# A change to a kernel

A Trainium2 kernel in Tile for eight cores. Each change is traced through the code before it is run; then its result is given, and at the end why.

## The inputs

From the reference program:

~~~python
kernel_name = 'mk_xattn_seq_d2_seqx_r2_90470f'
~~~

The reference program's inputs, by name, type and shape, before any split over the cores:

~~~text
x: bfloat16 [1, 4096, 512]
ctx_1024: bfloat16 [1, 3202, 512]
L0_xattn_W_q: bfloat16 [512, 128]
L0_xattn_W_k: bfloat16 [512, 128]
L0_xattn_W_v: bfloat16 [512, 128]
L0_xattn_W_o: bfloat16 [128, 512]
L0_xattn_w1: bfloat16 [512, 512]
L0_xattn_b1: bfloat16 [512]
L0_xattn_w2: bfloat16 [512, 512]
L0_xattn_b2: bfloat16 [512]
L1_xattn_Wq: bfloat16 [512, 512]
L1_xattn_Wkv: bfloat16 [1024, 512]
L1_xattn_Wo: bfloat16 [512, 512]
L1_xattn_bo: bfloat16 [512]
L1_xattn_ln_q_g: bfloat16 [512]
L1_xattn_ln_q_b: bfloat16 [512]
L1_xattn_ln_kv_g: bfloat16 [512]
L1_xattn_ln_kv_b: bfloat16 [512]
L1_xattn_W1: bfloat16 [2048, 512]
L1_xattn_b1: bfloat16 [2048]
L1_xattn_W2: bfloat16 [512, 2048]
L1_xattn_b2: bfloat16 [512]
~~~

## The kernel

This version passes the check below.

~~~python
import ml_dtypes
import numpy as np
from concourse import mybir
import concourse.bass as bass
A = mybir.AluOpType
F = mybir.ActivationFunctionType
dt = mybir.dt
BF, F32 = dt.bfloat16, dt.float32
GROUPS = [list(range(8))]
def input_shard_spec():
    e = ("core_a", "core_b", "hbm")
    return {
        "x": (None, e, None),
        "L1_xattn_Wkv": (e, None),
        "L0_xattn_w1": (e, None),
        "L0_xattn_w2": (e, None),
        "L1_xattn_Wq": (e, None),
        "L1_xattn_Wo": (e, None),
        "L1_xattn_W1": (e, None),
        "L1_xattn_W2": (None, e),
    }
def _consts():
    p = np.arange(128)
    c = {}
    c["ident"] = np.eye(128)
    c["even"] = ((p // 16) % 2 == 0)[:, None]
    c["odd"] = ((p // 16) % 2 == 1)[:, None]
    c["m0"] = p[:, None] // 16 == np.arange(8)[None, :]
    c["m1"] = np.stack(
        [(np.arange(16)[None, :] // 4 == g) & (p[:, None] // 32 == np.arange(16)[None, :] % 4) for g in range(4)], 1
    ).reshape(128, 64)
    c["vm"] = p[:, None] // 2 == np.arange(16)[None, :]
    c["sel"] = p[:, None] % 32 == np.arange(4)[None, :]
    h = np.arange(8).repeat(2)[None, :]
    c["st0"] = p[:, None] == 32 * (h // 2) + h % 2
    h = np.arange(16).repeat(2)[None, :]
    c["st1"] = p[:, None] == 32 * (h % 4) + h // 4
    off, cols, n = {}, [], 0
    for k, v in c.items():
        off[k] = (n, n + v.shape[1])
        n += v.shape[1]
        cols.append(v.astype(np.float32))
    return np.concatenate(cols, 1).astype(ml_dtypes.bfloat16), off
def kernel(tc, ins, outs):
    nc = tc.nc
    V, S, G, T = nc.vector, nc.scalar, nc.gpsimd, nc.tensor
    carr, coff = _consts()
    ctab = nc.inline_tensor(carr, name="const_table")
    pid = nc.sync.partition_id()
    stack = []
    def pool(**kw):
        c = tc.psum_pool(**kw) if kw.pop("psum", False) else tc.sbuf_pool(**kw)
        p = c.__enter__()
        stack.append(c)
        return p
    def close():
        stack.pop().__exit__(None, None, None)
    kp = pool(name="keep", bufs=1)
    ptp = pool(name="pp", bufs=4)
    tp = pool(name="t4", bufs=1)
    sp = pool(name="ps", bufs=2, psum=True)
    ap_ = pool(name="pa", bufs=1, psum=True)
    mp = pool(name="pm", bufs=1, psum=True)
    gp0 = pool(name="gat0", bufs=1)
    gp = pool(name="gat1", bufs=1)
    early = pool(name="early", bufs=1)
    ctx, x = ins["ctx_1024"], ins["x"]
    c_own = early.tile([128, 4, 512], BF, name="c_own")
    nc.sync.dma_start(
        out=c_own[:, 0:3, :], in_=ctx[0, bass.ds(pid * 384, 384), :].rearrange("(t p) d -> p t d", p=128)
    )
    cst = kp.tile([128, carr.shape[1]], BF, name="cst")
    S.dma_start(out=cst[:], in_=ctab[:, :])
    cs = lambda k: cst[:, coff[k][0] : coff[k][1]]
    ident = cs("ident")
    w0 = kp.tile([128, 3, 4, 128], BF, name="w0")
    x0 = kp.tile([128, 4, 512], BF, name="x0")
    xload = lambda q: q.dma_start(out=x0[:], in_=x[0, :, :].rearrange("(t p) d -> p t d", p=128))
    ld = lambda q, i, k: q.dma_start(
        out=w0[:, i, :, :], in_=ins["L0_xattn_" + k][:, :].rearrange("(t p) o -> p t o", p=128)
    )
    xload(S)
    nc.sync.dma_start(out=c_own[:, 3, :], in_=ctx[0, 3072:3200, :])
    ld(nc.sync, 0, "W_k")
    c_tail = kp.tile([2, 512], BF, name="c_tail")
    nc.sync.dma_start(out=c_tail[:], in_=ctx[0, 3200:3202, :])
    ld(nc.sync, 2, "W_q")
    ld(nc.sync, 1, "W_v")
    wkvN = early.tile([128, 512], BF, name="wkvN")
    nc.sync.dma_start(out=wkvN[:], in_=ins["L1_xattn_Wkv"][:, :])
    w4N = early.tile([64, 4, 512], BF, name="w4N")
    for i, k in enumerate(("L0_xattn_w1", "L0_xattn_w2", "L1_xattn_Wq", "L1_xattn_Wo")):
        nc.sync.dma_start(out=w4N[:, i, :], in_=ins[k][:, :])
    W1N = early.tile([128, 2, 512], BF, name="W1N")
    nc.sync.dma_start(out=W1N[:], in_=ins["L1_xattn_W1"][:, :].rearrange("(t p) d -> p t d", p=128))
    W2N = early.tile([128, 4, 256], BF, name="W2N")
    nc.sync.dma_start(out=W2N[:], in_=ins["L1_xattn_W2"][:, :].rearrange("(t p) d -> p t d", p=128))
    vecs = kp.tile([36, 128], BF, name="vecs")
    r = 0
    voff = {}
    for k in ("L1_xattn_b1", "L1_xattn_ln_kv_g", "L1_xattn_ln_kv_b", "L1_xattn_ln_q_g", "L1_xattn_ln_q_b", "L0_xattn_b1"):
        n = ins[k].shape[0] // 128
        nc.sync.dma_start(out=vecs[r : r + n, :], in_=ins[k][:].rearrange("(t p) -> t p", p=128))
        voff[k] = r
        r += n
    rows = kp.tile([1, 3, 512], BF, name="rows")
    for i, k in enumerate(("L0_xattn_b2", "L1_xattn_bo", "L1_xattn_b2")):
        nc.sync.dma_start(out=rows[:, i, :], in_=ins[k][None, :])
    V.tensor_scalar(rows[:, 2, :], rows[:, 2, :], 2.0, None, op0=A.mult)
    wo0 = kp.tile([128, 512], BF, name="wo0")
    nc.sync.dma_start(out=wo0[:], in_=ins["L0_xattn_W_o"][:, :])
    ones = kp.tile([128, 128], BF, name="ones")
    V.memset(ones[:], 1.0)
    neghalf = kp.tile([128, 4], F32, name="neghalf")
    V.memset(neghalf[:], -0.5)
    def ptile(dtype=F32):
        v = mp.tile([128, 512], F32, name="m", tag="m")[:]
        return v if dtype == F32 else v.bitcast(dtype)
    vec = kp.tile([128, 36], F32, name="vec")
    vv = lambda k, i: vec[:, voff[k] + i : voff[k] + i + 1]
    copy = V.tensor_copy
    def rows_T(src, n, fin):
        for i in range(0, 4, 2):
            p = ptile(BF)
            for j in range(2):
                for t in range(n):
                    o = (j * n + t) * 128
                    T.transpose(p[:, o : o + 128], src[:, t, (i + j) * 128 : (i + j + 1) * 128], ident)
                if n == 4 and j == 0:
                    yield 430
            fin(i, p[:, 0 : 2 * n * 128].rearrange("p (j c) -> p j c", j=2))
            yield -215 * n if n < 4 else -430
    def idle(n):
        for _ in range(n):
            yield None
    def chain(*gens):
        for g in gens:
            yield from g
    def run(gen):
        for _ in gen:
            pass
    def bcast(dst, src):
        with tc.collective(replica_groups=GROUPS, shared_outs=[dst], sems=1) as cc:
            (rv,) = cc.sems
            inc = cc.remote_dma_broadcast_einops(dst, src, remote_sem=rv, repeat="R p f -> S p R f")
            cc.wait_inc(rv, inc, acquire=[dst])
    def big():
        t = sp.tile([128, 3, 512], F32, name="s", tag="s")
        return t[:].rearrange("p a b -> p (a b)")
    acc_now = [ap_.tile([128, 512], F32, name="acc", tag="acc")]
    V.memset(acc_now[0][:], 0.0)
    def warm(cols, dst=None):
        while cols > 30:
            T.matmul(
                acc_now[0][:, 272:512] if dst is None else dst, zz[:, 0:128], zz[:], start=dst is not None, stop=False,
                skip_group_check=True,
            )
            cols -= 240
    zz = kp.tile([128, 240], BF, name="zz")
    V.memset(zz[:], 0.0)
    cT = early.tile([128, 4, 514], BF, name="cT", tag="cT")
    L0N = 384 + 3 * 136
    own0 = kp.tile([128, L0N], BF, name="own0")
    rem0 = kp.tile([128, 128 + 136], BF, name="rem0")
    kt0 = kp.tile([128, 2], BF, name="kt0")
    xT = early.tile([128, 4, 512], BF, name="xT", tag="xT")
    qe = kp.tile([128, 2, 512], BF, name="qe")
    mk = kp.tile([128, 2], F32, name="mk")
    gat0 = gp0.tile([128, 8, L0N], BF, name="gat0")
    kb0 = kp.tile([128, 8, 2], BF, name="kb0")
    vb0 = kp.tile([16, 2, 4, 17], BF, name="vb0")
    rep = kp.tile([128, 4, 16, 2], BF, name="rep")
    reph = kp.tile([128, 4, 16, 2], BF, name="reph")
    vm = cs("vm")
    wkvO = early.tile([128, 512], BF, name="wkvO")
    wkvG = early.tile([128, 8, 512], BF, name="wkvG")
    wkG = lambda g, i: wkvG[:, g, i * 128 : (i + 1) * 128]
    wvG = lambda i: wkvG[:, 4:8, i * 128 : (i + 1) * 128]
    ov = own0[:, 384:].rearrange("p (t h d) -> p t h d", t=3, d=17)
    rv_ = rem0[:, 128:264].rearrange("p (h d) -> p h d", d=17)
    V.memset(ov[:, :, :, 16:17], 1.0)
    V.memset(rv_[:, :, 16:17], 1.0)
    def ln_parts(src, np_, n, nm, dst):
        st = kp.tile([128, n, 6], F32, name=nm + "st", tag=nm + "st")
        mv = kp.tile([128, n, 2], F32, name=nm + "mv", tag=nm + "mv")
        rs = kp.tile([128, n], F32, name=nm + "rs", tag=nm + "rs")
        def stats(t):
            V.bn_stats(st[:np_, t, :], src[:np_, t, :])
            V.bn_aggr(mv[:np_, t, :], st[:np_, t, :])
        def rstd():
            V.tensor_scalar(rs[:np_, :], mv[:np_, :, 1], 1e-5, None, op0=A.add)
            G.tensor_tensor(rs[:np_, :], rs[:np_, :], neghalf[:np_, 0:n], op=A.pow)
        def norm(dst=dst):
            for t in range(n):
                V.tensor_scalar(
                    dst[:np_, t, :], src[:np_, t, :], mv[:np_, t, 0:1], rs[:np_, t : t + 1], op0=A.subtract, op1=A.mult
                )
        return stats, rstd, norm
    def ln(src, np_, n, nm, dst):
        stats, rstd, norm = ln_parts(src, np_, n, nm, dst)
        for t in range(n):
            stats(t)
        rstd()
        norm()
    def startT(src, dst, pa, pb, order):
        for i0, p, cp in ((2, pa, copy), (0, pb, S.copy)):
            for i in range(2):
                for t in order:
                    T.transpose(
                        p[:, i * 512 + t * 128 : i * 512 + (t + 1) * 128], src[:, t, (i0 + i) * 128 : (i0 + i + 1) * 128], ident
                    )
            cp(dst[:, i0 : i0 + 2, 0:512], p[:, 0:1024].rearrange("p (i c) -> p i c", i=2))
    def tail0_cT():
        p = ptile(BF)
        for i in range(4):
            T.transpose(p[:, i * 2 : i * 2 + 2], c_tail[:, i * 128 : (i + 1) * 128], ident[0:2, 0:2])
        copy(cT[:, :, 512:514], p[:, 0:8].rearrange("p (i c) -> p i c", c=2))
        copy(rep[:], cT[:, :, 512:514].unsqueeze(2).to_broadcast([128, 4, 16, 2]))
    def tail0():
        p = ptile()
        for i in range(4):
            T.matmul(p[:, 256:258], w0[:, 0, i, :], cT[:, i, 512:514], start=(i == 0), stop=(i == 3), skip_group_check=True)
        for i in range(4):
            T.matmul(p[0:16, 0:128], rep[:, i, 0:8, :], w0[:, 1, i, :], start=False, stop=(i == 3), skip_group_check=True)
        def evac():
            copy(kt0[:], p[:, 256:258])
            V.tensor_tensor(
                kb0[:], kt0[:].unsqueeze(1).to_broadcast([128, 8, 2]), cs("m0").unsqueeze(2).to_broadcast([128, 8, 2]), op=A.mult
            )
            vm0 = vm[0:16, 0:8].rearrange("p (g e) -> p e g", e=2)
            pv0 = p[0:16, 0:128].rearrange("p (g e d) -> p e g d", e=2, d=16)
            for e in range(2):
                V.tensor_tensor(vb0[:, e, :, 0:16], pv0[:, e], vm0[:, e].unsqueeze(2).to_broadcast([16, 4, 16]), op=A.mult)
                copy(vb0[:, e, :, 16], vm0[:, e])
        return evac
    xh_ = []
    xht = kp.tile([2, 1, 512], BF, name="xht")
    def start():
        warmup = kp.tile([1, 1], F32, name="warmup")
        V.memset(warmup[:], 0.0)
        S.activation(warmup[:], warmup[:], F.Exp)
        copy(mk[:, 0:1], cs("even"))
        copy(mk[:, 1:2], cs("odd"))
        stats, rstd, norm = ln_parts(c_own, 128, 4, "cx", None)
        stats2, rstd2, norm2 = ln_parts(c_tail[:].rearrange("p (t d) -> p t d", t=1), 2, 1, "cy", xht)
        warm(240 * 16)
        startT(x0, xT, big().bitcast(BF), big().bitcast(BF), (0, 1, 2, 3))
        pc = ap_.tile([128, 512], F32, name="acc", tag="acc")[:].bitcast(BF)
        startT(c_own, cT, ptile(BF), pc, (3, 0, 1, 2))
        stats(3)
        stats(0)
        p = big()
        warm(960, p[:, 1024:1264])
        for i in (2, 3, 0, 1):
            T.matmul(p[:, 0:512], w0[:, 0, i, :], cT[:, i, 0:512], start=(i == 2), stop=(i == 1))
        copy(own0[:, 0:384], p[:, 0:384])
        copy(rem0[:, 0:128], p[:, 384:512])
        tail0_cT()
        pq = big()
        for i in (2, 3, 0, 1):
            T.matmul(pq[:, 0:512], w0[:, 2, i, :], xT[:, i, :], start=(i == 2), stop=(i == 1))
        masked = lambda lo, hi: [
            V.tensor_scalar(qe[:, e, lo:hi], pq[:, lo:hi], mk[:, e : e + 1], None, op0=A.mult) for e in range(2)
        ]
        masked(0, 256)
        masked(256, 512)
        warm(960, pc.bitcast(F32)[:, 272:512])
        def tails():
            tail0()()
            p = ap_.tile([128, 512], F32, name="acc", tag="acc")[:]
            for t in (3, 0, 1, 2):
                for i in range(4):
                    T.matmul(
                        p[:, t * 128 : (t + 1) * 128], cT[:, i, t * 128 : (t + 1) * 128], w0[:, 1, i, :],
                        start=(t == 3 and i == 0), stop=(i == 3), skip_group_check=True,
                    )
            pv_ = p[:, 0:512].rearrange("p (t h d) -> p t h d", t=4, d=16)
            copy(ov[:, :, :, 0:16], pv_[:, 0:3])
            copy(rv_[:, :, 0:16], pv_[:, 3])
            with tc.collective(replica_groups=GROUPS, shared_outs=[gat0[:]], sems=2) as cc:
                sk, sv = cc.sems
                ik = cc.remote_dma_broadcast_einops(gat0[:, :, 0:384], own0[:, 0:384], remote_sem=sk, repeat="R p f -> S p R f")
                iv = cc.remote_dma_broadcast_einops(gat0[:, :, 384:], own0[:, 384:], remote_sem=sv, repeat="R p f -> S p R f")
                cc.wait_inc(sk, ik, acquire=[gat0[:, :, 0:384]])
                cc.wait_inc(sv, iv, acquire=[gat0[:, :, 384:]])
        def norms():
            acc_now[0] = ap_.tile([128, 512], F32, name="acc", tag="acc")
            warm(240, acc_now[0][:, 272:512])
            stats(1)
            stats(2)
            stats2(0)
            rstd()
            rstd2()
            run(wshard_kv())
            xh_.append(early.tile([128, 4, 512], BF, name="xh", tag="xT"))
            norm(xh_[0])
            norm2()
        return {0: tails, 1: norms}
    w4O = kp.tile([128, 4, 4, 64], BF, name="w4O")
    w4G = kp.tile([128, 8, 1024], BF, name="w4G")
    w4C = kp.tile([128, 2, 4, 512], BF, name="w4C")
    w4L = lambda k, i, o: w4C[:, k // 2, i, o * 128 : (o + 1) * 128]
    w4R = lambda k, i: w4G[:, :, k * 256 + i * 64 : k * 256 + (i + 1) * 64]
    WO = kp.tile([128, 2048], BF, name="WO")
    def wshard_kv():
        p = ptile(BF)
        for i in range(4):
            T.transpose(p[:, i * 128 : (i + 1) * 128], wkvN[:, i * 128 : (i + 1) * 128], ident)
        copy(wkvO[:], p[:, 0:512])
        bcast(wkvG[:], wkvO[:])
        yield -430
    def wshards():
        p = ptile(BF)
        T.transpose(p[:, 0:36], vecs[:], ident[0:36, 0:36])
        copy(vec[:], p[:, 0:36])
        yield -50
        p = ptile(BF)
        for k in range(4):
            for i in range(4):
                o = k * 256 + i * 64
                T.transpose(p[:, o : o + 64], w4N[:, k, i * 128 : (i + 1) * 128], ident[0:64, 0:64])
        copy(w4O[:], p[:, 0:1024].rearrange("p (k i o) -> p k i o", k=4, i=4))
        bcast(w4G[:], w4O[:].rearrange("p k i o -> p (k i o)"))
        yield -900
    def wshards2():
        for h in range(2):
            p = ptile(BF)
            for a in range(2):
                for b in range(4):
                    src = W1N[:, a, b * 128 : (b + 1) * 128] if h == 0 else W2N[:, b, a * 128 : (a + 1) * 128]
                    T.transpose(p[:, (a * 4 + b) * 128 : (a * 4 + b + 1) * 128], src, ident)
                if a == 0:
                    yield 430
            copy(WO[:, h * 1024 : (h + 1) * 1024], p[:, 0:1024])
            yield -430
    L1N = 4 * 384 + 3 * 528
    rem1 = kp.tile([128, 4 * 128 + 528], BF, name="rem1")
    gat1 = gp.tile([128, 8, L1N], BF, name="gat1")
    kb1 = kp.tile([128, 4, 16, 2], BF, name="kb1")
    vb1 = kp.tile([32, 16, 33], BF, name="vb1")
    kt1 = kp.tile([128, 4, 2], BF, name="kt1")
    def affine(dst, i0, p, g, b):
        for j in range(2):
            V.tensor_scalar(dst[:, i0 + j], p[:, j], vv(g, i0 + j), vv(b, i0 + j), op0=A.mult, op1=A.add)
    hT_ = []
    def l1_kv():
        hT = early.tile([128, 4, 514], BF, name="hT", tag="cT")
        hT_.append(hT)
        own1 = early.tile([128, L1N], BF, name="own1")
        kvg, kvb = "L1_xattn_ln_kv_g", "L1_xattn_ln_kv_b"
        yield from rows_T(xh_[0], 4, lambda i, p: affine(hT[:, :, 0:512], i, p, kvg, kvb))
        p = ptile(BF)
        for i in range(4):
            T.transpose(p[:, i * 2 : i * 2 + 2], xht[:, 0, i * 128 : (i + 1) * 128], ident[0:2, 0:2])
        for i in range(4):
            V.tensor_scalar(hT[:, i, 512:514], p[:, i * 2 : i * 2 + 2], vv(kvg, i), vv(kvb, i), op0=A.mult, op1=A.add)
        yield -200
        for g in range(4):
            p = ptile()
            for i in range(4):
                T.matmul(p, wkG(g, i), hT[:, i, 0:512], start=(i == 0), stop=(i == 3))
                if i < 3:
                    yield 427
            copy(own1[:, g * 384 : (g + 1) * 384], p[:, 0:384])
            copy(rem1[:, g * 128 : (g + 1) * 128], p[:, 384:512])
            yield -427
        for t in range(4):
            p = ptile()
            for i in range(4):
                T.matmul(p, hT[:, i, t * 128 : (t + 1) * 128], wvG(i), start=(i == 0), stop=(i == 3))
                if i < 3:
                    yield 427
            d = (own1[:, 1536 + t * 528 : 1536 + (t + 1) * 528] if t < 3 else rem1[:, 512:1040]).rearrange("p (h d) -> p h d", d=33)
            copy(d[:, :, 0:32], p.rearrange("p (h d) -> p h d", d=32))
            V.memset(d[:, :, 32:33], 1.0)
            if t == 2:
                bcast(gat1[:], own1[:])
            yield -427
    def l1_tail():
        hT = hT_[0]
        p = ptile()
        for g in range(4):
            for i in range(4):
                T.matmul(
                    p[:, 2 * g : 2 * g + 2], wkG(g, i), hT[:, i, 512:514],
                    start=(g == 0 and i == 0), stop=(i == 3), skip_group_check=True,
                )
        copy(kt1[:].rearrange("p g k -> p (g k)"), p[:, 0:8])
        yield -450
        for g in range(4):
            V.tensor_tensor(
                kb1[:, g], kt1[:, g].unsqueeze(1).to_broadcast([128, 16, 2]),
                cs("m1")[:, g * 16 : (g + 1) * 16].unsqueeze(2).to_broadcast([128, 16, 2]), op=A.mult,
            )
        copy(reph[:], hT[:, :, 512:514].unsqueeze(2).to_broadcast([128, 4, 16, 2]))
        yield -1
        p = ptile()
        for i in range(4):
            T.matmul(p[0:32, 0:512], reph[:, i, :, :], wvG(i), start=(i == 0), stop=(i == 3))
            if i < 3:
                yield 427
        V.tensor_tensor(
            vb1[:, :, 0:32], p[0:32, 0:512].rearrange("p (h d) -> p h d", d=32),
            vm[0:32, :].unsqueeze(2).to_broadcast([32, 16, 32]), op=A.mult,
        )
        copy(vb1[:, :, 32], vm[0:32, :])
        yield -1
    def w4copies():
        for k in range(2):
            copy(
                w4C[:, k].rearrange("p i (r o) -> p r i o", r=8),
                w4G[:, :, k * 512 : k * 512 + 256].rearrange("p r (i o) -> p r i o", i=4),
            )
            yield -1
    sel = kp.tile([128, 4, 128], BF, name="sel")
    def row_max(ng, qn, qf, kall, ktail, _):
        mT = tp.tile([128, 256], BF, name="mT", tag="f0", bufs=1)
        for qt in range(qn // 128):
            mc = tp.tile([128, 128], BF, name="mc", tag="o0T", bufs=2)
            V.memset(mc[:], 0.0)
            for g in range(ng):
                for j in range(4):
                    q = qf(g, j)[:, qt * 128 : (qt + 1) * 128]
                    part = ptp.tile([128, 4], F32, name="part", tag="part", bufs=2)
                    for c in range(3):
                        st = sp.tile([128, 3, 512], F32, name="s", tag="s")
                        for b in range(3):
                            if c * 3 + b < 8:
                                T.matmul(st[:, b, 0:384], q, kall(c * 3 + b, g, j), start=True, stop=True)
                        nb = 3 if c < 2 else 2
                        V.tensor_reduce(part[:, c : c + 1], st[:, 0:nb, 0:384], axis=mybir.AxisListType.XY, op=A.max)
                        if c == 2:
                            T.matmul(st[:, 2, 0:128], q, ktail(g, j)[0], start=True, stop=True)
                            T.matmul(st[:, 2, 128:130], q, ktail(g, j)[1], start=True, stop=True)
                            V.tensor_reduce(part[:, 3:4], st[:, 2, 0:130], axis=mybir.AxisListType.X, op=A.max)
                    V.tensor_reduce(
                        mc[:, 32 * j + g : 32 * j + g + 1], part[:], axis=mybir.AxisListType.X, op=A.max, negate=True
                    )
            p = ptile(BF)
            T.transpose(p[:, 0:128], mc[:], ident)
            copy(mT[:, qt * 128 : (qt + 1) * 128], p[:, 0:128])
        return mT
    pend = []
    def drain(n):
        while len(pend) > n:
            f, a = pend.pop(0)
            f(*a)
    def attention(ng, qn, scale, kf, qf, vf, tail_q, tail_k, ntail, acc_init, acc_out, dv, misc, rate, skip, burst, dense, fin, fill, rcs, mx, done=lambda g: None, limit=800, final=False, hooks={}):
        ptl = ptp.tile([32, 256], BF, name="ptl", tag="ptl", bufs=2)
        Pr = ptp.tile([128, 4, 512], BF, name="Pr", tag="Pr", bufs=1)
        mT = row_max(ng, qn, qf, *mx) if mx else None
        def qk(out, kt, g, j):
            T.matmul(out, kf(kt, g, j), qf(g, j), start=True, stop=not mx)
            if mx:
                T.matmul(out, sel[32 * j : 32 * j + 32, g], mT[32 * j : 32 * j + 32, 0:qn], start=False, stop=True)
        accs = {}
        w = 4 * (dv + 1)
        nq = qn // 128
        nk = 512 // qn
        last = 24 // nk * 4 - 1
        def start_group(g):
            a = accs[g] = ap_.tile([128, 512], F32, name="acc", tag="acc")
            acc_now[0] = a
            for qt in range(nq):
                T.matmul(
                    a[:, qt * w : (qt + 1) * w], ptl[0:ntail, qt * 128 : (qt + 1) * 128], acc_init(g),
                    start=(qt == 0), stop=False, skip_group_check=True,
                )
            for j in range(4):
                pv1(g, j, Pr[:, j, g * qn : (g + 1) * qn], vf(24, g, j), False)
        def pv1(g, j, P, vap, stop):
            for qt in range(nq):
                o = qt * w + j * (dv + 1)
                T.matmul(
                    accs[g][:, o : o + dv + 1], P[:, qt * 128 : (qt + 1) * 128], vap,
                    start=False, stop=stop, skip_group_check=True,
                )
        def end_group(g):
            c = accs[g][:, 0 : nq * w].rearrange("p (q h d) -> p q h d", q=nq, d=dv + 1)
            if not (final and g == ng - 1):
                cc = ptp.tile([128, 2, 4, dv + 1], F32, name="accs", tag="accs", bufs=2)
                copy(cc[:, 0:nq], c)
                c = cc
            rc = rcs(g)
            done(g)
            V.reciprocal(rc, c[:, 0:nq, :, dv])
            for qt in range(nq):
                V.tensor_tensor(
                    acc_out(g, qt), c[:, qt, :, 0:dv], rc[:, qt].unsqueeze(2).to_broadcast([128, 4, dv]), op=A.mult
                )
        def pv(ch, P):
            for b, (g, u, j) in enumerate(ch):
                if g not in accs:
                    start_group(g)
                fin = u == last
                for n in range(nk):
                    pv1(g, j, P[:, b, n * qn : (n + 1) * qn], vf((u // 4) * nk + n, g, j), fin and n == nk - 1)
                if fin:
                    end_group(g)
        credit = burst
        used = 0
        units = [(g, u, u % 4) for g in range(ng) for u in range(last + 1)]
        chunks = [None, None] + [units[i : i + 3] for i in range(0, len(units), 3)]
        for ci, ch in enumerate(chunks):
            st = sp.tile([128, 3, 512], F32, name="s", tag="s")
            if ci < 2:
                js = (0, 1, 2) if ci == 0 else (3,)
                for g in range(ng):
                    for b, j in enumerate(js):
                        qk(st[:, b, g * qn : (g + 1) * qn], 24, g, j)
                if ci == 1:
                    for n, (kk, qq) in enumerate(zip(tail_k, tail_q)):
                        T.matmul(st[0:ntail, 1, 0:qn], kk, qq, start=(n == 0), stop=(n == len(tail_k) - 1 and not mx))
                    if mx:
                        T.matmul(st[0:ntail, 1, 0:qn], mx[2], mT[:, 0:qn], start=False, stop=True)
                    S.activation(ptl[0:ntail, 0:qn], st[0:ntail, 1, 0:qn], F.Exp, scale=scale)
                S.activation(
                    Pr[:, js[0] : js[-1] + 1, 0 : ng * qn], st[:, 0 : len(js), 0 : ng * qn], F.Exp, scale=scale
                )
            else:
                for n in range(nk):
                    for b, (g, u, j) in enumerate(ch):
                        qk(st[:, b, n * qn : (n + 1) * qn], (u // 4) * nk + n, g, j)
                P = ptp.tile([128, 3, 512], BF, name="P", tag="P")
                S.activation(P[:], st[:], F.Exp, scale=scale)
                pend.append((pv, (ch, P)))
            if ci in hooks:
                hooks[ci]()
            if dense and (ci > 1 or not hooks):
                if final and ci >= len(chunks) - 6:
                    warm(900 - used)
                elif ci < 6:
                    warm(1500 if ci == 0 else 1000 if ci == 1 else (1300 if hooks else 750) - 0.8 * used)
                else:
                    warm(dense - 0.8 * used)
            if ci >= 2:
                drain(2)
            used = 0
            if ci >= skip:
                credit = min(credit + rate, limit + 500)
                while credit > 0 and used < limit:
                    c = next(misc, -1)
                    if c is None or c == -1:
                        c = next(fill, -1)
                        while c is not None and c > 0:
                            used += c
                            c = next(fill, -1)
                        if c is None or c == -1:
                            break
                    used += abs(c)
                    credit -= abs(c)
                    if c < 0:
                        break
            if fin and ci == len(chunks) - 3:
                run(misc)
    v0 = lambda kt, e, g: (
        (gat0[:, kt // 3, 384 + (kt % 3) * 136 : 384 + (kt % 3 + 1) * 136] if kt < 24 else rem0[:, 128:264])
        .rearrange("p (g e d) -> p g e d", e=2, d=17)[:, g, e, :]
    )
    k0 = lambda kt, g: (
        gat0[32 * g : 32 * g + 32, kt // 3, (kt % 3) * 128 : (kt % 3 + 1) * 128] if kt < 24 else rem0[32 * g : 32 * g + 32, 0:128]
    )
    o0 = kp.tile([128, 4, 4, 2, 16], BF, name="o0")
    kb0f = kb0[:].rearrange("p h k -> p (h k)")
    def attn0(hf, misc, rate, skip, burst=0, fin=False, fill=iter(()), slow=False, hooks={}):
        q = lambda e, lo, hi: qe[lo:hi, e, hf * 256 : (hf + 1) * 256]
        attention(
            2, 256, 0.25, lambda kt, e, g: k0(kt, g), lambda e, g: q(e, 32 * g, 32 * g + 32), v0,
            [q(0, 0, 128), q(1, 0, 128)], [kb0f, kb0f], 16,
            lambda e: vb0[:, e, :, :].rearrange("p g d -> p (g d)"), lambda e, qt: o0[:, 2 * hf + qt, :, e, :], 16,
            misc, rate, skip, burst, 0 if slow else 700, fin, fill, lambda e: rcAll[:, hf * 16 + e * 8 : hf * 16 + e * 8 + 8].rearrange("p (q h) -> p q h", q=2),
            slow and (
                lambda r, e, g: gat0[32 * g : 32 * g + 32, r, 0:384],
                lambda e, g: (rem0[32 * g : 32 * g + 32, 0:128], kt0[32 * g : 32 * g + 32, :]),
                cs("st0"),
            ),
            hooks=hooks, limit=850,
        )
    def bias_row(i, p):
        T.matmul(p, ones[0:1, :], rows[:, i, :], start=False, stop=True)
    t4 = lambda shape, nm, b=2: tp.tile(shape, BF, name=nm, tag=nm, bufs=b)
    x1 = x2 = x3 = x0
    q1 = kp.tile([128, 4, 512], BF, name="q1")
    def mm4(p, lhs, rhs, bias=None):
        for i in range(4):
            T.matmul(p, lhs(i), rhs(i), start=(i == 0), stop=(i == 3 and bias is None))
            if i < 3:
                yield 427
        if bias is not None:
            bias_row(bias, p)
    def mid(hf):
        hs = slice(2 * hf, 2 * hf + 2)
        o0T = t4([128, 256], "o0T")
        p = ptile(BF)
        for t in range(2):
            T.transpose(p[:, t * 128 : (t + 1) * 128], o0[:, 2 * hf + t].rearrange("p g e d -> p (g e d)"), ident)
        copy(o0T[:], p[:, 0:256])
        yield -214
        yield None
        for t in range(2):
            p = ptile()
            T.matmul(p, o0T[:, t * 128 : (t + 1) * 128], wo0[:], start=True, stop=True)
            V.tensor_tensor(x1[:, 2 * hf + t, :], p, x0[:, 2 * hf + t, :], op=A.add)
            yield -427
        yield None
        x1T = t4([128, 4, 256], "xT")
        yield from rows_T(x1[:, hs], 2, lambda i, p: copy(x1T[:, i : i + 2, :], p))
        f0 = t4([128, 4, 256], "f0", 1)
        for o in range(0, 4, 2):
            p = ptile()
            for j in range(2):
                for i in range(4):
                    T.matmul(
                        p[:, j * 256 : (j + 1) * 256], w4L(0, i, o + j), x1T[:, i, :],
                        start=(j == 0 and i == 0), stop=(i == 3), skip_group_check=True,
                    )
                    if i % 2 and not (i == 3 and j == 1):
                        yield 427
            for j in range(2):
                V.tensor_scalar(f0[:, o + j, :], p[:, j * 256 : (j + 1) * 256], vv("L0_xattn_b1", o + j), 0.0, op0=A.add, op1=A.max)
            yield -427
        for t in range(2):
            p = ptile()
            yield from mm4(p, lambda i: f0[:, i, t * 128 : (t + 1) * 128], lambda i: w4R(1, i), 0)
            V.tensor_tensor(x2[:, 2 * hf + t, :], p, x1[:, 2 * hf + t, :], op=A.add)
            yield -850
        xh2 = t4([128, 2, 512], "xh2", 1)
        ln(x2[:, hs], 128, 2, "q%d" % hf, xh2)
        yield from idle(5)
        h2T = t4([128, 4, 256], "xT")
        yield from rows_T(xh2, 2, lambda i, p: affine(h2T, i, p, "L1_xattn_ln_q_g", "L1_xattn_ln_q_b"))
        for g in range(0, 4, 2):
            p = ptile()
            for j in range(2):
                for i in range(4):
                    T.matmul(
                        p[:, j * 256 : (j + 1) * 256], w4L(2, i, g + j), h2T[:, i, :],
                        start=(j == 0 and i == 0), stop=(i == 3), skip_group_check=True,
                    )
                    if i % 2 and not (i == 3 and j == 1):
                        yield 427
            copy(q1[:, g : g + 2, hf * 256 : (hf + 1) * 256], p.rearrange("p (j c) -> p j c", j=2))
            yield -427
    v1 = lambda kt, h: (
        gat1[:, kt // 3, 1536 + (kt % 3) * 528 + h * 33 : 1536 + (kt % 3) * 528 + (h + 1) * 33]
        if kt < 24 else rem1[:, 512 + h * 33 : 512 + (h + 1) * 33]
    )
    k1 = lambda kt, g, j: (
        gat1[32 * j : 32 * j + 32, kt // 3, g * 384 + (kt % 3) * 128 : g * 384 + (kt % 3 + 1) * 128]
        if kt < 24 else rem1[32 * j : 32 * j + 32, g * 128 : (g + 1) * 128]
    )
    o1, ended = {}, set()
    rcAll = kp.tile([128, 96], F32, name="rcAll")
    def attn1(qi, misc, rate, skip, burst=0, slow=False):
        o1[qi] = tp.tile([128, 1, 16, 32], BF, name="o1", tag="o1", bufs=2)
        q = lambda g, lo, hi: q1[lo:hi, g, qi * 128 : (qi + 1) * 128]
        attention(
            4, 128, 32.0**-0.5, k1, lambda g, j: q(g, 32 * j, 32 * j + 32), lambda kt, g, j: v1(kt, 4 * g + j),
            [q(g, 0, 128) for g in range(4)], [kb1[:, g].rearrange("p h k -> p (h k)") for g in range(4)], 32,
            lambda g: vb1[:, 4 * g : 4 * g + 4, :].rearrange("p h d -> p (h d)"),
            lambda g, qt: o1[qi][:, 0, 4 * g : 4 * g + 4, :], 32, misc, rate, skip, burst, 0 if slow else 500, qi == 0,
            iter(()), lambda g: rcAll[:, 32 + qi * 16 + g * 4 : 36 + qi * 16 + g * 4].rearrange("p (q h) -> p q h", q=1),
            slow and (
                lambda r, g, j: gat1[32 * j : 32 * j + 32, r, g * 384 : (g + 1) * 384],
                lambda g, j: (rem1[32 * j : 32 * j + 32, g * 128 : (g + 1) * 128], kt1[32 * j : 32 * j + 32, g, :]),
                cs("st1"),
            ),
            lambda g: ended.add((qi, g)), 900, qi == 3,
        )
    def up_bias(p, o):
        T.matmul(
            p, vecs[0:16, :], ident[0:16, o : o + 4].unsqueeze(2).to_broadcast([16, 4, 128]), start=True, stop=False,
            skip_group_check=True,
        )
    def silu2(f, p):
        e = tp.tile([128, 512], F32, name="sg", tag="sg", bufs=2)
        S.activation(e[:], p, F.Tanh, scale=0.5)
        yield -427
        V.scalar_tensor_tensor(f, e[:], 1.0, p, op0=A.add, op1=A.mult)
    def residual(y, p, x):
        V.scalar_tensor_tensor(y, p, 0.5, x, op0=A.mult, op1=A.add)
    def store(q, qi, r0, r1, lo, hi, src):
        q.dma_start(
            out=outs[0][0].rearrange("(r t p) d -> t p r d", p=128, t=4)[qi, :, r0:r1, lo:hi], in_=src
        )
    def post(qi):
        one = slice(qi, qi + 1)
        o1T = t4([128, 4, 128], "yT")
        yield from rows_T(o1[qi][:].rearrange("p t h d -> p t (h d)"), 1, lambda i, p: copy(o1T[:, i : i + 2, :], p))
        p = ptile()
        yield from mm4(p, lambda i: o1T[:, i, :], lambda i: w4R(3, i), 1)
        V.tensor_tensor(x3[:, qi, :], p, x2[:, qi, :], op=A.add)
        yield -850
        yield None
        x3T = t4([128, 4, 128], "yT")
        yield from rows_T(x3[:, one], 1, lambda i, p: copy(x3T[:, i : i + 2, :], p))
        f1 = t4([128, 16, 128], "f1", 1)
        for o in range(0, 16, 4):
            p = ptile()
            up_bias(p, o)
            for j in range(4):
                yield 427
                for i in range(4):
                    T.matmul(
                        p[:, j * 128 : (j + 1) * 128], W1L(i, o + j), x3T[:, i, :],
                        start=False, stop=(i == 3), skip_group_check=True,
                    )
            yield from silu2(f1[:, o : o + 4, :].rearrange("p j q -> p (j q)"), p)
            yield None
        y = t4([128, 512], "y")
        p = ptile()
        for i in range(16):
            T.matmul(p, f1[:, i, :], W2R(i), start=(i == 0), stop=False)
            yield 427
        bias_row(2, p)
        residual(y[:], p, x3[:, qi, :])
        yield -427
        yg = late["p"].tile([128, 8, 512], BF, name="yg", tag="yg")
        bcast(yg[:], y[:])
        for r in range(0, 8, 4):
            store(nc.sync, qi, r, r + 4, 0, 512, yg[:, r : r + 4, :])
        yield None
    last = {}
    def woL(i, r):
        return w4G[:, r, 768 + i * 64 : 768 + (i + 1) * 64]
    def wo_T(p, i, o1T, stop):
        for r in range(8):
            T.matmul(
                p[64 * (r % 2) : 64 * (r % 2) + 64, (r // 2) * 128 : (r // 2 + 1) * 128], woL(i, r), o1T[:, i, :],
                start=False, stop=stop, skip_group_check=True,
            )
    def pre(qi):
        o1T = last["o1T"] = t4([128, 4, 128], "yT")
        while (qi, 2) not in ended:
            yield None
        p = ptile(BF)
        for g in range(3):
            T.transpose(p[:, g * 128 : (g + 1) * 128], o1[qi][:, 0, 4 * g : 4 * g + 4, :].rearrange("p h d -> p (h d)"), ident)
        copy(o1T[:, 0:3, :], p[:, 0:384].rearrange("p (g q) -> p g q", g=3))
        yield -320
        p = last["x3T"] = ptile()
        for t in range(4):
            T.matmul(
                p[:, t * 128 : (t + 1) * 128], x2[:, qi, t * 128 : (t + 1) * 128], ident, start=(t == 0), stop=False,
                skip_group_check=True,
            )
        for t in range(4):
            T.matmul(
                p[:, t * 128 : (t + 1) * 128], rows[:, 1, t * 128 : (t + 1) * 128], ones[0:1, :], start=False, stop=False,
                skip_group_check=True,
            )
        yield 850
        for g in range(3):
            wo_T(p, g, o1T, False)
            yield 850
    def post_last(qi, side):
        o1T, p3 = last["o1T"], last["x3T"]
        acc = lambda: ap_.tile([128, 512], F32, name="acc", tag="acc")[:]
        bA = big()
        up = [bA[:, 0:512], None, None, big()[:, 0:512]]
        spare = bA[:, 1024:1264]
        warm(240, spare)
        pt = acc().bitcast(BF)
        T.transpose(pt[:, 0:128], o1[qi][:, 0, 12:16, :].rearrange("p h d -> p (h d)"), ident)
        copy(o1T[:, 3, :], pt[:, 0:128])
        warm(720, spare)
        wo_T(p3, 3, o1T, True)
        x3T = t4([128, 4, 128], "yT")
        copy(x3T[:, 0:2, :], p3[:, 0:256].rearrange("p (i q) -> p i q", i=2))
        S.copy(x3T[:, 2:4, :], p3[:, 256:512].rearrange("p (i q) -> p i q", i=2))
        warm(720, spare)
        up[2] = acc()
        f1 = t4([128, 16, 128], "f1", 1)
        for n in (0, 2, 3, 1):
            if n == 1:
                up[1] = ptile()
            up_bias(up[n], 4 * n)
            for i in range(4):
                for j in range(4):
                    T.matmul(
                        up[n][:, j * 128 : (j + 1) * 128], W1L(i, 4 * n + j), x3T[:, i, :],
                        start=False, stop=(i == 3), skip_group_check=True,
                    )
            run(silu2(f1[:, 4 * n : 4 * n + 4, :].rearrange("p j q -> p (j q)"), up[n]))
            if n == 2:
                bC = big()
                px = bC[:, 0:512].bitcast(BF)[:, 0:512]
                for i in range(4):
                    T.transpose(px[:, i * 128 : (i + 1) * 128], x3T[:, i, :], ident)
                copy(x3[:, qi, :], px)
                count = side(bC[:, 512:1024])
                next(count)
            if n == 3:
                run(count)
        y = t4([128, 512], "y")
        yg = late["p"].tile([128, 2, 8, 256], BF, name="yg", tag="yg")
        ps = [bC[:, 1024:1536], acc()]
        cols = [slice(h * 256, (h + 1) * 256) for h in range(2)]
        for n, part in enumerate(((0, 1, 2, 3, 8, 9, 10, 11, 12, 13, 14, 15), (4, 5, 6, 7))):
            for h in range(2):
                for i in part:
                    T.matmul(ps[h][:, 0:256], f1[:, i, :], W2R(i)[:, cols[h]], start=(i == 0), stop=False)
                if n:
                    T.matmul(ps[h][:, 0:256], ones[0:1, :], rows[:, 2, cols[h]], start=False, stop=True)
                    residual(y[:, cols[h]], ps[h][:, 0:256], x3[:, qi, cols[h]])
        with tc.collective(replica_groups=GROUPS, shared_outs=[yg[:]], sems=2) as cc:
            inc = [
                cc.remote_dma_broadcast_einops(yg[:, h], y[:, cols[h]], remote_sem=cc.sems[h], repeat="R p f -> S p R f")
                for h in range(2)
            ]
            for h in range(2):
                cc.wait_inc(cc.sems[h], inc[h], acquire=[yg[:, h]])
        for h in range(2):
            for n, r in enumerate(range(0, 8, 4)):
                store((nc.sync, nc.scalar)[n], qi, r, r + 4, h * 256, (h + 1) * 256, yg[:, h, r : r + 4, :])
    eng = {mybir.EngineType.PE, mybir.EngineType.Activation, mybir.EngineType.DVE}
    none = iter(())
    late = {}
    def tolate():
        close()
        late["p"] = pool(name="late", bufs=1, reuse_waits="tile")
        late["W"] = late["p"].tile([128, 8, 2048], BF, name="WG")
        bcast(late["W"][:], WO[:])
        yield None
    W1L = lambda i, o: late["W"][:, o // 2, (o % 2) * 512 + i * 128 : (o % 2) * 512 + (i + 1) * 128]
    W2R = lambda i: late["W"][:, i // 2, 1024 + (i % 2) * 512 : 1024 + (i % 2 + 1) * 512]
    flag = kp.tile([1, 1], mybir.dt.int32, name="flag")
    def guard(p):
        ok = tp.tile([128, 96], F32, name="ok", tag="sg", bufs=2)
        V.tensor_scalar(ok[:], rcAll[:], 1e-15, None, op0=A.is_ge)
        V.scalar_tensor_tensor(ok[:], rcAll[:], 1e15, ok[:], op0=A.is_le, op1=A.mult)
        cnt = kp.tile([128, 1], BF, name="cnt")
        with nc.allow_low_precision("counts up to 96"):
            V.tensor_reduce(cnt[:], ok[:], axis=mybir.AxisListType.X, op=A.add)
        yield
        T.matmul(p[:, 0:1], ones[:], cnt[:], start=True, stop=True)
        bad = kp.tile([128, 16], BF, name="bad")
        V.tensor_scalar(bad[:], p[:, 0:1].to_broadcast([128, 16]), 128.0 * 96.0, None, op0=A.not_equal)
        bads = kp.tile([128, 8, 16], BF, name="bads")
        bcast(bads[:], bad[:])
        V.tensor_reduce(flag[:], bads[0:1], axis=mybir.AxisListType.XY, op=A.max)
    with tc.manual_schedule(engines=eng):
        hooks = start()
        m = chain(wshards(), l1_kv())
        f = chain(wshards2(), w4copies(), l1_tail())
        attn0(0, m, 850.0, 5, 0.0, False, f, hooks=hooks)
        m = chain(m, mid(0), f, tolate())
        attn0(1, m, 850.0, 4, 0.0, True, f)
        attn1(0, mid(1), 700.0, 4, 0.0)
        m = none
        for qi in (1, 2, 3):
            m = chain(m, post(qi - 1))
            if qi == 3:
                m = chain(m, pre(3))
            attn1(qi, m, 850.0, 4, 0.0)
        drain(0)
        run(m)
        post_last(3, guard)
    redo = nc.values_load(flag[0:1, 0:1], min_val=0, max_val=1)
    with tc.If(redo != 0):
        xload(nc.sync)
        copy(sel[:], cs("sel").unsqueeze(2).to_broadcast([128, 4, 128]))
        for hf in range(2):
            attn0(hf, none, 0.0, 99, slow=True)
            drain(0)
            run(mid(hf))
        for qi in range(4):
            attn1(qi, none, 0.0, 99, slow=True)
            drain(0)
            run(post(qi))
    while stack:
        close()
~~~

## The check

Each version is built for the chip and then run in the instruction-level simulator with its race detector on. The run must end, and the outputs must be finite and agree with the reference within bounds. A version can fail by a data race, a semaphore race, a deadlock, NaN or inf, wrong values, a read of memory that it has not written, or a refusal by the build. The simulator fills memory that was never written with NaN and refuses most reads of bytes that still belong to an earlier tile. Tile gives a tile its slot at its first write; tiles of one tag take their slots in the order in which the code first writes them, while other ready work may be reordered; a deadlock over slots is found when the kernel is built.

## Change 1, to the kernel above

~~~diff
--- before.py
+++ after.py
@@ -210,29 +210,20 @@
                         p[:, i * 512 + t * 128 : i * 512 + (t + 1) * 128], src[:, t, (i0 + i) * 128 : (i0 + i + 1) * 128], ident
                     )
             cp(dst[:, i0 : i0 + 2, 0:512], p[:, 0:1024].rearrange("p (i c) -> p i c", i=2))
-    def tail0_cT():
-        p = ptile(BF)
+    def tail0_cT(p):
         for i in range(4):
             T.transpose(p[:, i * 2 : i * 2 + 2], c_tail[:, i * 128 : (i + 1) * 128], ident[0:2, 0:2])
         copy(cT[:, :, 512:514], p[:, 0:8].rearrange("p (i c) -> p i c", c=2))
         copy(rep[:], cT[:, :, 512:514].unsqueeze(2).to_broadcast([128, 4, 16, 2]))
-    def tail0():
+    def tail0_v():
         p = ptile()
         for i in range(4):
-            T.matmul(p[:, 256:258], w0[:, 0, i, :], cT[:, i, 512:514], start=(i == 0), stop=(i == 3), skip_group_check=True)
-        for i in range(4):
-            T.matmul(p[0:16, 0:128], rep[:, i, 0:8, :], w0[:, 1, i, :], start=False, stop=(i == 3), skip_group_check=True)
-        def evac():
-            copy(kt0[:], p[:, 256:258])
-            V.tensor_tensor(
-                kb0[:], kt0[:].unsqueeze(1).to_broadcast([128, 8, 2]), cs("m0").unsqueeze(2).to_broadcast([128, 8, 2]), op=A.mult
-            )
-            vm0 = vm[0:16, 0:8].rearrange("p (g e) -> p e g", e=2)
-            pv0 = p[0:16, 0:128].rearrange("p (g e d) -> p e g d", e=2, d=16)
-            for e in range(2):
-                V.tensor_tensor(vb0[:, e, :, 0:16], pv0[:, e], vm0[:, e].unsqueeze(2).to_broadcast([16, 4, 16]), op=A.mult)
-                copy(vb0[:, e, :, 16], vm0[:, e])
-        return evac
+            T.matmul(p[0:16, 0:128], rep[:, i, 0:8, :], w0[:, 1, i, :], start=(i == 0), stop=(i == 3))
+        vm0 = vm[0:16, 0:8].rearrange("p (g e) -> p e g", e=2)
+        pv0 = p[0:16, 0:128].rearrange("p (g e d) -> p e g d", e=2, d=16)
+        for e in range(2):
+            V.tensor_tensor(vb0[:, e, :, 0:16], pv0[:, e], vm0[:, e].unsqueeze(2).to_broadcast([16, 4, 16]), op=A.mult)
+            copy(vb0[:, e, :, 16], vm0[:, e])
     xh_ = []
     xht = kp.tile([2, 1, 512], BF, name="xht")
     def start():
@@ -245,29 +236,33 @@
         stats2, rstd2, norm2 = ln_parts(c_tail[:].rearrange("p (t d) -> p t d", t=1), 2, 1, "cy", xht)
         warm(240 * 16)
         startT(x0, xT, big().bitcast(BF), big().bitcast(BF), (0, 1, 2, 3))
-        pc = ap_.tile([128, 512], F32, name="acc", tag="acc")[:].bitcast(BF)
-        startT(c_own, cT, ptile(BF), pc, (3, 0, 1, 2))
+        acc_now[0] = ap_.tile([128, 512], F32, name="acc", tag="acc")
+        startT(c_own, cT, ptile(BF), acc_now[0][:].bitcast(BF), (3, 0, 1, 2))
+        p = big()
+        tail0_cT(p[:, 512:1024].bitcast(BF))
         stats(3)
-        stats(0)
-        p = big()
-        warm(960, p[:, 1024:1264])
+        warm(480, p[:, 1024:1264])
+        pq = ptile()
+        for i in (2, 3, 0, 1):
+            T.matmul(pq[:, 0:512], w0[:, 2, i, :], xT[:, i, :], start=(i == 2), stop=(i == 1))
         for i in (2, 3, 0, 1):
             T.matmul(p[:, 0:512], w0[:, 0, i, :], cT[:, i, 0:512], start=(i == 2), stop=(i == 1))
-        copy(own0[:, 0:384], p[:, 0:384])
-        copy(rem0[:, 0:128], p[:, 384:512])
-        tail0_cT()
-        pq = big()
-        for i in (2, 3, 0, 1):
-            T.matmul(pq[:, 0:512], w0[:, 2, i, :], xT[:, i, :], start=(i == 2), stop=(i == 1))
+        for i in range(4):
+            T.matmul(p[:, 1024:1026], w0[:, 0, i, :], cT[:, i, 512:514], start=(i == 0), stop=(i == 3))
         masked = lambda lo, hi: [
             V.tensor_scalar(qe[:, e, lo:hi], pq[:, lo:hi], mk[:, e : e + 1], None, op0=A.mult) for e in range(2)
         ]
         masked(0, 256)
+        copy(rem0[:, 0:128], p[:, 384:512])
+        copy(own0[:, 0:384], p[:, 0:384])
+        copy(kt0[:], p[:, 1024:1026])
+        V.tensor_tensor(
+            kb0[:], kt0[:].unsqueeze(1).to_broadcast([128, 8, 2]), cs("m0").unsqueeze(2).to_broadcast([128, 8, 2]), op=A.mult
+        )
         masked(256, 512)
-        warm(960, pc.bitcast(F32)[:, 272:512])
-        def tails():
-            tail0()()
-            p = ap_.tile([128, 512], F32, name="acc", tag="acc")[:]
+        warm(240, acc_now[0][:, 272:512])
+        def values():
+            p = ptile()
             for t in (3, 0, 1, 2):
                 for i in range(4):
                     T.matmul(
@@ -284,8 +279,8 @@
                 cc.wait_inc(sk, ik, acquire=[gat0[:, :, 0:384]])
                 cc.wait_inc(sv, iv, acquire=[gat0[:, :, 384:]])
         def norms():
-            acc_now[0] = ap_.tile([128, 512], F32, name="acc", tag="acc")
-            warm(240, acc_now[0][:, 272:512])
+            tail0_v()
+            stats(0)
             stats(1)
             stats(2)
             stats2(0)
@@ -295,7 +290,7 @@
             xh_.append(early.tile([128, 4, 512], BF, name="xh", tag="xT"))
             norm(xh_[0])
             norm2()
-        return {0: tails, 1: norms}
+        return {2: values, 3: norms}
     w4O = kp.tile([128, 4, 4, 64], BF, name="w4O")
     w4G = kp.tile([128, 8, 1024], BF, name="w4G")
     w4C = kp.tile([128, 2, 4, 512], BF, name="w4C")
@@ -534,7 +529,7 @@
                 else:
                     warm(dense - 0.8 * used)
             if ci >= 2:
-                drain(2)
+                drain(3 if hooks and ci < 8 else 2)
             used = 0
             if ci >= skip:
                 credit = min(credit + rate, limit + 500)
@@ -796,13 +791,14 @@
         yg = late["p"].tile([128, 2, 8, 256], BF, name="yg", tag="yg")
         ps = [bC[:, 1024:1536], acc()]
         cols = [slice(h * 256, (h + 1) * 256) for h in range(2)]
-        for n, part in enumerate(((0, 1, 2, 3, 8, 9, 10, 11, 12, 13, 14, 15), (4, 5, 6, 7))):
-            for h in range(2):
-                for i in part:
-                    T.matmul(ps[h][:, 0:256], f1[:, i, :], W2R(i)[:, cols[h]], start=(i == 0), stop=False)
-                if n:
-                    T.matmul(ps[h][:, 0:256], ones[0:1, :], rows[:, 2, cols[h]], start=False, stop=True)
-                    residual(y[:, cols[h]], ps[h][:, 0:256], x3[:, qi, cols[h]])
+        late4, early12 = (4, 5, 6, 7), (0, 1, 2, 3, 8, 9, 10, 11, 12, 13, 14, 15)
+        for h, part in ((0, early12), (1, early12[:6]), (0, late4), (1, early12[6:]), (1, late4)):
+            for i in part:
+                T.matmul(ps[h][:, 0:256], f1[:, i, :], W2R(i)[:, cols[h]], start=(i == 0), stop=(i == 7))
+            if 0 in part:
+                T.matmul(ps[h][:, 0:256], ones[0:1, :], rows[:, 2, cols[h]], start=False, stop=False)
+            if part is late4:
+                residual(y[:, cols[h]], ps[h][:, 0:256], x3[:, qi, cols[h]])
         with tc.collective(replica_groups=GROUPS, shared_outs=[yg[:]], sems=2) as cc:
             inc = [
                 cc.remote_dma_broadcast_einops(yg[:, h], y[:, cols[h]], remote_sem=cc.sems[h], repeat="R p f -> S p R f")
~~~

### Trace

1. Diff hunks, in order.
 - `tail0_cT(p)` now takes its PSUM operand from the caller. It still writes `cT[:, :, 512:514]` and `rep`.
 - `tail0` becomes `tail0_v`: one PSUM `ptile`, matmuls into `p[0:16, 0:128]`, then `vb0`. The `kt0`/`kb0` work moves out of it.
 - `start()`: `acc_now[0]` becomes the acc tile used by `startT`. `p = big()` holds three banks: K result, tail transposes, and warm then tail K. `pq` becomes a `ptile`. Copies to `rem0`, `own0`, `kt0` and `kb0` are reordered.
 - `tails` becomes `values`, with its PSUM from `ptile()` (tag `m`) in place of tag `acc`. The `gat0` collective stays inside it.
 - `norms` gains `tail0_v()` and `stats(0)` and loses its own acc tile.
 - The returned hooks change from `{0: tails, 1: norms}` to `{2: values, 3: norms}`.
 - `drain(2)` becomes `drain(3 if hooks and ci < 8 else 2)`.
 - `post_last`: the W2 matmul order and the flags on `ps[0]` and `ps[1]` change.

2. `tail0_cT(p[:, 512:1024].bitcast(BF))`. `big()` is [128, 1536] fp32, so columns 512 to 1023 are its second bank. The transposes write bf16 columns 0 to 7, in pairs that are whole aligned 4-byte words: offsets 0, 2, 4 and 6 with width 2. The Trainium skill's PSUM page says such a transpose lands each element at its own address. `c_tail` is loaded by DMA and `ident` by `cst`. The copy to `cT[:, :, 512:514]` precedes `rep` on the same engine. Legal.

3. Three banks of `p`: is one group's start clearing another's bits? K goes to columns 0 to 511 with `start=(i == 2)`. Tail K goes to 1024:1026 with `start=(i == 0)`, in the third bank. `warm(480, p[:, 1024:1264])` issues two matmuls with start=True into that third bank before the tail K group, which starts afresh. A zero region is one 2 KiB bank, so the groups are apart. Closed by the column offsets.

4. Slots in `start()`. Tag `s` has two buffers: two `big()` tiles for `x0`, then `p` takes the first one's slot after its evacuation copy. Tag `m` has one: the `startT` ptile is evacuated by `copy`, then `pq` is written and is read by both `masked` calls before `values` writes its own ptile. Tag `acc` has one: the initial memset tile is used by `warm(240 * 16)` and is followed by the new `acc_now[0]`, evacuated by `S.copy`. `warm(240, acc_now[0][:, 272:512])` then overwrites part of it with start=True after that copy; the later `warm` calls without `dst` hit columns it has written. No cycle appears.

5. Producers for chunks 0 and 1. `qk(..., 24, g, j)` reads `rem0[32 * g : 32 * g + 32, 0:128]`, written by `copy(rem0[:, 0:128], p[:, 384:512])`, and `qe`, written by both `masked` calls. At `ci == 1` the tail reads `kb0f`, now written in `start()` from `kt0`. `kt0` comes from `p[:, 1024:1026]` after four matmuls over `cT[:, i, 512:514]`. All of these precede `attn0`. Closed.

6. Hooks and chunks. `chunks = [None, None] + [units[i : i + 3] ...]`, with `units` of length 2 × 48 = 96 for `ng = 2`: nk = 512 // 256 = 2, and last = 24 // 2 * 4 - 1 = 47. So ci 0 and 1 are the remainder chunks, and ci 2 is the first chunk over gathered keys.
 Order inside one trip: `st` tile, then the `if ci < 2` / `else` branch with its matmuls and Exp, then `if ci in hooks: hooks[ci]()`.
 Trip ci = 0: the remainder matmuls only; 0 is no longer a hook.
 Trip ci = 1: remainder j = 3 and the tail; 1 is no longer a hook.
 Trip ci = 2: ch = [(0,0,0), (0,1,1), (0,2,2)]. The loop `for n in range(nk)` issues `qk(st[:, b, n * qn : (n + 1) * qn], (u // 4) * nk + n, g, j)`, that is kt = 0 and kt = 1. `k0` gives `gat0[32 * g : 32 * g + 32, kt // 3, ...]` for kt < 24, so this reads gat0 slot 0, columns 0:128 and 128:256. Only after the Exp and the append to `pend` does `hooks[2]()` run.

7. Who writes `gat0` before that read? Its mentions are the `gp0.tile(...)` call, which gives no slot, the collective now in `values`, the readers `v0` and `k0`, and the slow path. No memset touches it. The first write is `cc.remote_dma_broadcast_einops(gat0[:, :, 0:384], own0[:, 0:384], ...)` with its `wait_inc(sk, ik, acquire=[gat0[:, :, 0:384]])`, inside `values`, now called from `hooks[2]`. In the old code the call sat in `hooks[0]`, two trips before the read. Now it is traced after the six matmuls of trip 2.
 Could scheduling move the broadcast ahead? The read precedes the write in the code, so dependency tracking makes the write wait for the read (WAR). PE order is also fixed by `tc.manual_schedule(engines=eng)`. The read cannot obtain that later data. Its tile has not been written or placed at that point. This is a read of never-written memory, on every schedule.

8. Could another path save trip 2? `start()` calls neither `values` nor any broadcast; it ends with `return {2: values, 3: norms}`. `attn0(0, ..., hooks=hooks)` is the only caller of the hooks. The finding stands.

9. The `drain` change. Tag `P` is in `ptp` with bufs=4. With threshold 3, `pend` reaches 4 at ci = 5 and one entry runs, leaving three. The P of ci = 6 then needs the slot of ci = 2, whose `pv` has been issued. Four tiles fit four slots. The first `pv` at ci = 5 calls `start_group(0)`, which reads `vb0` (from `norms` at ci = 3) and `rem0[:, 128:264]` (from `values` at ci = 2), both earlier. Closed. At ci = 8 the threshold returns to 2 and two entries run, which is harmless.

10. `norms` at ci = 3: `tail0_v` takes the `m` slot after `values` evacuated its ptile, and `rep` is already written. `stats(0)` to `stats(2)` join `stats(3)` before `rstd()`. `xh` takes the tag `xT` slot after the `pq` matmuls. Fine.

11. `post_last`: h = 0 gets early12 plus the bias, then late4. h = 1 gets early12[:6] = (0,1,2,3,8,9) plus the bias, then early12[6:] = (10 to 15), then late4. Each half covers 16 indices and one bias, starts at i = 0 and stops at i = 7. `ps[0]` and `ps[1]` are in different banks, so the interleaving clears nothing. `0 in part` holds only for the first part of each half, and `part is late4` names the same tuple. Correct.

12. Weighing: the arithmetic, slots and flags elsewhere close. The certain fault is trip ci = 2 of the first `attn0`, where K matmuls read `gat0` before the collective that first writes it has been issued. It comes before any output and does not depend on timing. The forecast is a read of memory that was never written.

Verdict before the run: it reads memory that it has not written, or goes out of bounds (chance of passing: 3 in 100).

### Result

The version read memory that it had not written, or went out of bounds.

~~~text
concourse.bass_interp.WorkerFailure: Worker process crashed during simulation: 1 (exit code 1), 2 (exit code 1), 3 (exit code 1), 4 (exit code 1), 5 (exit code 1), 6 (exit code 1), 7 (exit code 1), 8 (exit code 1)
Worker 1 raised RuntimeError: Attempt to read data for sbuf tensor gat0_177 (id: 29) accessed memory that's uninitialized
(The other workers' errors are in this exception's `raised`, and on stderr.)
~~~

## Trying a fix

Steps 6 and 7 found this. The message's `gat0_177` is `gat0`; trip `ci == 2` reads it before `hooks[2]` issues its broadcast, set off by `return {2: values, 3: norms}`. The broadcast must be traced before that trip: `hooks[1]` suffices, keeping both remainder chunks ahead.

~~~diff
--- before.py
+++ after.py
@@ -291,5 +291,5 @@
             norm(xh_[0])
             norm2()
-        return {2: values, 3: norms}
+        return {1: values, 3: norms}
     w4O = kp.tile([128, 4, 4, 64], BF, name="w4O")
     w4G = kp.tile([128, 8, 1024], BF, name="w4G")
~~~

At `ci == 1` the broadcast and its acquire declarations precede the first gathered read, so that read waits for the data. For its matmuls `values` needs only `cT`, `w0` and the `m` slot, freed once both `masked` calls have read `pq`. `norms` stays at 3, before the first `pv` at 5, which needs `vb0`. Four `P` slots still suffice. The remaining risk is a fault elsewhere in the large change that the early crash hid; none shows in the code. Chance of passing: 88 in 100.

The patched version passed the check.

The pass confirms that tracing `values` one trip earlier closes the read; the patched version was not run on a chip. The patch cures the fault and gives up only the delay of `values` past the first gathered trip. Hook 0 would also precede the read. To "`values` needs only `cT`, `w0` and the `m` slot" add `own0[:, 0:384]`, which its key broadcast sends, and the columns of `own0[:, 384:]` that `V.memset(ov[:, :, :, 16:17], 1.0)` sets, which its other broadcast sends. No run tested the other hunks alone.

## Why change 1 failed

The deciding rule comes from the code's order and the message: dependencies are taken in code order, so a read traced before the first write of its bytes waits for nothing. Before the change the hook ran at ci = 0, two trips before the first gathered read.

A chip would be harmed too: by that order the first score matmuls would use whatever bytes lay in SBUF, giving wrong scores (not run).

The trace in hindsight. Steps 6 and 7 decided it, and they hold. The result settles the doubt left in step 12 between a build cycle, a NaN and an unwritten read: the run reached the simulator and stopped on the read. The patched version's pass agrees with steps 9 to 11 on the `drain` threshold, `norms` at ci = 3 and the order in `post_last`. Step 7's remark that scheduling cannot move the broadcast ahead rests on dependencies following code order, which both results agree with.

To carry over. When a change moves code that first writes a buffer, find the earliest read of each part of that buffer in code order, and see that the write of that part is traced before it. If the write and the read fall in one loop trip, compare their places inside the trip.
